# A change to a kernel

A Trainium2 kernel in Tile for eight cores. Each change is traced through the code before it is run; then its result is given, and at the end why.

## The inputs

From the reference program:

~~~python
kernel_name = 'mk_adaln_d1_jaxref_r4_e1a56e'
~~~

The reference program's inputs, by name, type and shape, before any split over the cores:

~~~text
L0_attn_x: bfloat16 [4, 2048, 256]
L0_attn_w_qkv: bfloat16 [256, 768]
L0_attn_w_proj: bfloat16 [256, 256]
L0_attn_b_proj: bfloat16 [256]
L0_ffn_gate_w: bfloat16 [8, 256]
L0_ffn_w_gate: bfloat16 [8, 256, 352]
L0_ffn_w_up: bfloat16 [8, 256, 352]
L0_ffn_w_down: bfloat16 [8, 352, 256]
L0_ffn_sw_gate: bfloat16 [256, 704]
L0_ffn_sw_up: bfloat16 [256, 704]
L0_ffn_sw_down: bfloat16 [704, 256]
L0_c: bfloat16 [4, 256]
L0_wmod: bfloat16 [256, 1536]
~~~

## The kernel

This version passes the check below.

~~~python
import numpy as np
import concourse.bass as bass
import concourse.tile as tile
from concourse import mybir
BF = mybir.dt.bfloat16
F32 = mybir.dt.float32
I32 = mybir.dt.int32
A = mybir.ActivationFunctionType
OP = mybir.AluOpType
AX = mybir.AxisListType
S, D, H, HD = 2048, 256, 16, 16
E, F, FS = 8, 352, 704
NF = 28
EF = E * F
EPS = 1e-5
SAFE = 60.0
def input_shard_spec():
    b = ("core_a", "core_b")
    return {"L0_attn_x": (b, None, None), "L0_c": (b, None)}
def _tables():
    import ml_dtypes
    bf = ml_dtypes.bfloat16
    inv = 1.0 / 10000.0 ** (np.arange(0, HD, 2, dtype=np.float32) / HD)
    p = np.arange(128)
    ropek = np.zeros((2, 128, 16, 3, 8), np.float32)
    ropeq = np.zeros((2, 128, 8, 3, 8), np.float32)
    mask = np.zeros((2, 128, 64), np.float32)
    nmask = np.zeros((2, 128, 2, 4, 128), np.float32)
    for c in range(2):
        for b in range(16):
            own = p < 64
            pos = 128 * b + 2 * (p % 64) + np.where(own, c, 1 - c)
            a = pos[:, None].astype(np.float32) * inv[None]
            ropek[c, :, b, 0], ropek[c, :, b, 1], ropek[c, :, b, 2] = np.cos(a), np.sin(a), -np.sin(a)
        for i in range(8):
            a = (256 * i + 2 * p + c)[:, None].astype(np.float32) * inv[None]
            ropeq[c, :, i, 0], ropeq[c, :, i, 1], ropeq[c, :, i, 2] = np.cos(a), np.sin(a), -np.sin(a)
        kpos = 2 * (p % 64) + np.where(p < 64, c, 1 - c)
        qpos = 2 * np.arange(64) + c
        mask[c] = np.where(kpos[:, None] <= qpos[None, :], 3e38, 0.0)
        for t in range(2):
            for b in range(4):
                qp = 256 * t + 2 * p + c
                nmask[c, :, t, b] = np.where(128 * b + kpos[None, :] <= qp[:, None], 0.0, -1e30)
    ropeq *= 0.25
    ident = np.eye(128, dtype=np.float32)
    tri = np.zeros((128, 8, 8), np.float32)
    for e in range(8):
        tri[:, e, :e] = 1.0
    return dict(
        ropek=ropek.reshape(2, 128, -1).astype(bf),
        ropeq=ropeq.reshape(2, 128, -1).astype(bf),
        mask=mask.astype(bf),
        nmask=nmask.reshape(2, 128, -1).astype(bf),
        identb=ident.astype(bf),
        identf=ident,
        tri=tri.reshape(128, 64),
    )
def kernel(tc, ins, outs):
    nc = tc.nc
    out = outs[0]
    T = {k: nc.inline_tensor(v, name=f"tbl_{k}") for k, v in _tables().items()}
    x, cvec, wmod_d = ins["L0_attn_x"], ins["L0_c"], ins["L0_wmod"]
    par = nc.sync.partition_id() % 2
    cdram = nc.dram_tensor("cdram", [5, 8, 256], BF)
    from contextlib import ExitStack
    with ExitStack() as st:
        con = st.enter_context(tc.sbuf_pool(name="con", bufs=1))
        wk = st.enter_context(tc.sbuf_pool(name="wk", bufs=2))
        ppool = st.enter_context(tc.sbuf_pool(name="pp", bufs=3))
        ps = st.enter_context(tc.psum_pool(name="ps", bufs=1))
        ET = mybir.EngineType
        GROUPS = [(0, 1), (2, 3), (4, 5), (6,), (7,)]
        pending = []
        def drain(keep=0):
            while len(pending) > keep:
                pending.pop(0)()
        def work(shape, dt=F32, name="work"):
            drain(2)
            return ps.tile(shape, dt, name=name, tag="work", bufs=3)
        identb = con.tile([128, 128], BF, name="identb")
        identf = con.tile([128, 128], F32, name="identf")
        xo = con.tile([128, 8, D], BF, name="xo")
        xt = con.tile([128, 8, D], BF, name="xt")
        xv = x[:, :, :].rearrange("o (i p two) d -> two p (o i) d", p=128, two=2)
        other = 1 - par
        def load_x(G):
            nc.sync.dma_start(out=xo[:, 2 * G:2 * G + 2, :], in_=xv[bass.ds(par, 1), :, 2 * G:2 * G + 2, :].squeeze(0))
            nc.sync.dma_start(out=xt[:, 2 * G:2 * G + 2, :], in_=xv[bass.ds(other, 1), :, 2 * G:2 * G + 2, :].squeeze(0))
        cT = con.tile([128, 2], BF, name="cT")
        wmod = con.tile([128, 2, 6 * D], BF, name="wmod", tag="wm")
        wmv = wmod_d[:, :].rearrange("(k p) n -> p k n", p=128)
        wqkv = con.tile([128, 2, 768], BF, name="wqkv")
        ropek = con.tile([128, 16, 3, 8], BF, name="ropek")
        ropeq = con.tile([128, 8, 3, 8], BF, name="ropeq")
        mask = con.tile([128, 64], BF, name="mask")
        nmask = con.tile([128, 2, 512], BF, name="nmask")
        kmax = con.tile([128, 1], F32, name="kmax")
        wproj = con.tile([128, 2, D], BF, name="wproj")
        bproj = con.tile([128, D], BF, name="bproj")
        gatew = con.tile([8, D], BF, name="gatew")
        tri = con.tile([128, 8, 8], F32, name="tri")
        wg = con.tile([128, 2, NF * 128], BF, name="wg")
        wu = con.tile([128, 2, NF * 128], BF, name="wu")
        wd = con.tile([128, NF, D], BF, name="wd")
        mhalf = con.tile([128, 4], F32, name="mhalf")
        th = con.tile([128, 2], F32, name="th")
        sc = con.tile([128, 2], BF, name="sc")
        modv = con.tile([128, 8], F32, name="modv")
        def load_early():
            load_x(0)
            with nc.allow_non_contiguous_dma(reason="256 elements"):
                nc.scalar.dma_start(out=cT[:], in_=cvec[0, :].rearrange("(k p) -> p k", p=128))
            nc.scalar.dma_start(out=wmod[:, :, 0:512], in_=wmv[:, :, 0:512])
            nc.scalar.dma_start(out=identb[:], in_=T["identb"][:, :])
            nc.scalar.dma_start(out=identf[:], in_=T["identf"][:, :])
            nc.sync.dma_start(out=wqkv[:], in_=ins["L0_attn_w_qkv"][:, :].rearrange("(k p) n -> p k n", p=128))
            nc.sync.dma_start(out=ropek[:].rearrange("p a b c -> p (a b c)"), in_=T["ropek"][bass.ds(par, 1), :, :].squeeze(0))
            nc.sync.dma_start(out=ropeq[:].rearrange("p a b c -> p (a b c)"), in_=T["ropeq"][bass.ds(par, 1), :, :].squeeze(0))
            nc.sync.dma_start(out=mask[:], in_=T["mask"][bass.ds(par, 1), :, :].squeeze(0))
            load_x(1)
            nc.sync.dma_start(out=wmod[:, :, 512:], in_=wmv[:, :, 512:])
            for G in range(2, 4):
                load_x(G)
            nc.sync.dma_start(out=nmask[:].rearrange("p a b -> p (a b)"), in_=T["nmask"][bass.ds(par, 1), :, :].squeeze(0))
            nc.sync.dma_start(out=wproj[:], in_=ins["L0_attn_w_proj"][:, :].rearrange("(k p) n -> p k n", p=128))
            nc.sync.dma_start(out=bproj[:], in_=ins["L0_attn_b_proj"][:].unsqueeze(0).to_broadcast([128, D]))
            nc.sync.dma_start(out=gatew[:], in_=ins["L0_ffn_gate_w"][:, :])
            nc.sync.dma_start(out=tri[:].rearrange("p a b -> p (a b)"), in_=T["tri"][:, :])
            for w, en, sn in ((wg, "L0_ffn_w_gate", "L0_ffn_sw_gate"), (wu, "L0_ffn_w_up", "L0_ffn_sw_up")):
                nc.sync.dma_start(out=w[:, :, EF:EF + FS], in_=ins[sn][:, :].rearrange("(k p) f -> p k f", p=128))
                for k in range(2):
                    nc.sync.dma_start(
                        out=w[:, k, 0:EF].rearrange("p (e f) -> p e f", e=E),
                        in_=ins[en][:, k * 128:(k + 1) * 128, :].rearrange("e p f -> p e f"),
                    )
            nc.sync.dma_start(
                out=wd[:, 0:22, :], in_=ins["L0_ffn_w_down"][:, :, :].rearrange("e f d -> (e f) d").rearrange("(t p) d -> p t d", p=128)
            )
            nc.sync.dma_start(out=wd[:, 22:27, :], in_=ins["L0_ffn_sw_down"][0:640, :].rearrange("(t p) d -> p t d", p=128))
            for w in (wg, wu):
                nc.gpsimd.memset(w[:, :, 27 * 128 + 64:], 0.0)
            nc.gpsimd.memset(wd[64:128, 27, :], 0.0)
            nc.sync.dma_start(out=wd[0:64, 27, :], in_=ins["L0_ffn_sw_down"][640:704, :])
        def mod_cols(dst, blocks):
            pm = work([128, 512], name="pm")
            for n, blk in enumerate(blocks):
                for k in range(2):
                    nc.tensor.matmul(pm[:, n:n + 1], lhsT=wmod[:, k, blk * 128:(blk + 1) * 128], rhs=sc[:, k:k + 1],
                                     start=(n == 0 and k == 0), stop=(k == 1), skip_group_check=True)
            nc.vector.tensor_copy(modv[:, dst:dst + 2], pm[:, 0:2])
            nc.vector.tensor_scalar_add(modv[:, dst + 2:dst + 4], pm[:, 2:4], 1.0)
        def mod_first():
            nc.scalar.activation(th[:], cT[:], A.Tanh, scale=0.5)
            nc.vector.tensor_scalar(out=th[:], in0=th[:], scalar1=0.5, scalar2=0.5, op0=OP.mult, op1=OP.add)
            nc.vector.tensor_tensor(out=sc[:], in0=th[:], in1=cT[:], op=OP.mult)
            mod_cols(0, (0, 1, 2, 3))
        qpad = [con.tile([128, 2, H, 32], BF, name=f"qpad{G}") for G in range(2)]
        kpad = [con.tile([128, 4, H, 32], BF, name=f"kpad{G}") for G in range(2)]
        KT = con.tile([128, 4, S], BF, name="KT")
        QT = con.tile([128, 4, 1024], BF, name="QT")
        V = [con.tile([128, 4, H, 32], BF, name=f"V{G}") for G in range(4)]
        def vpad(G):
            nc.gpsimd.memset(V[G][:, :, :, 16:32], 0.0)
            nc.gpsimd.memset(V[G][:, :, :, 16:17], 1.0)
        preps, posts, bulk = [], [], []
        def pads(G):
            nc.gpsimd.memset(kpad[G][:, :, :, 16:32], 0.0)
            nc.gpsimd.memset(kpad[G][:, :, :, 16:17], 1.0)
            nc.gpsimd.memset(qpad[G][:, :, :, 16:32], 0.0)
        gab = con.tile([128, 2, D], F32, name="gab")
        bg = con.tile([128, D], F32, name="bg")
        gT = con.tile([128, 2, 8], F32, name="gT")
        def setup2():
            mod_cols(4, (6, 7, 8, 9))
            yield 250
            pg = work([128, 2, D], name="pg")
            for k in range(2):
                for n, blk in enumerate((2, 5)):
                    nc.tensor.matmul(pg[:, n, :], lhsT=sc[:, k:k + 1].to_broadcast([128, 128]), rhs=wmod[:, k, blk * D:(blk + 1) * D],
                                     start=(n == 0 and k == 0), stop=(k == 1), skip_group_check=True)
            sgn = wk.tile([128, 2, D], F32, name="sgn", tag="f2k", bufs=2)
            mag = wk.tile([128, 2, D], F32, name="mag", tag="f2k", bufs=2)
            nc.vector.tensor_scalar(out=sgn[:], in0=pg[:], scalar1=0.0, scalar2=2.0, op0=OP.is_ge, op1=OP.mult)
            nc.scalar.activation(mag[:], pg[:], A.Abs)
            nc.gpsimd.tensor_scalar_max(mag[:], mag[:], 0.25)
            yield 500
            nc.vector.scalar_tensor_tensor(out=gab[:], in0=sgn[:], scalar=-1.0, in1=mag[:], op0=OP.add, op1=OP.mult)
            yield 260
            nc.gpsimd.tensor_scalar_mul(gab[:, 1, :], gab[:, 1, :], 0.5)
            for k in range(2):
                nc.gpsimd.tensor_tensor(out=wproj[:, k, :], in0=wproj[:, k, :], in1=gab[:, 0, :], op=OP.mult)
            yield 260
            nc.gpsimd.tensor_tensor(out=bg[:], in0=bproj[:], in1=gab[:, 0, :], op=OP.mult)
            yield 260
            for G in (2, 3):
                vpad(G)
                yield 260
            pgt = work([128, 2, 8], BF, name="pgt")
            for k in range(2):
                nc.tensor.transpose(pgt[:, k, :], gatew[:, k * 128:(k + 1) * 128], identb[0:8, 0:8])
            nc.vector.tensor_copy(gT[:], pgt[:])
            yield 100
        def ln_stats(tiles, tag):
            n = len(tiles)
            mv = wk.tile([128, n, 2], F32, name=f"mv_{tag}")
            for j, t in enumerate(tiles):
                s6 = wk.tile([128, 6], F32, name=f"s6_{tag}", bufs=4)
                nc.vector.bn_stats(s6[:], t)
                nc.vector.bn_aggr(mv[:, j, :], s6[:])
            rs = wk.tile([128, n], F32, name=f"rs_{tag}")
            nc.vector.tensor_scalar_add(rs[:], mv[:, :, 1], EPS)
            nc.gpsimd.tensor_tensor(out=rs[:], in0=rs[:], in1=mhalf[:, 0:n], op=OP.pow)
            return mv, rs
        def prep(G):
            act = G < 3
            srcs = [xo[:, 2 * G, :], xo[:, 2 * G + 1, :], xt[:, 2 * G, :], xt[:, 2 * G + 1, :]]
            mv, rs = ln_stats(srcs, "a")
            xn = wk.tile([128, 4, D], BF, name="xn", tag="xn")
            yield 0
            for j in range(4):
                nc.vector.tensor_scalar(out=xn[:, j, :], in0=srcs[j], scalar1=mv[:, j, 0:1], scalar2=rs[:, j:j + 1], op0=OP.subtract, op1=OP.mult)
            yield 0
            hT = wk.tile([128, 2, 4, 128], BF, name="hT", bufs=1)
            for k in range(2):
                pt = work([128, 4, 128], BF, name="pt")
                for j in range(4):
                    nc.tensor.transpose(pt[:, j, :], xn[:, j, k * 128:(k + 1) * 128], identb[:])
                for par_ in range(2):
                    o_ = hT[:, k, :, par_ * 64:(par_ + 1) * 64]
                    i_ = pt[:, 2 * par_:2 * par_ + 2, :].rearrange("p i (a r) -> p (i a) r", a=2)
                    if par_ and act:
                        nc.scalar.activation(o_, i_, A.Identity, scale=modv[:, 2 + k:3 + k], bias=modv[:, k:k + 1])
                    else:
                        nc.vector.tensor_scalar(out=o_, in0=i_, scalar1=modv[:, 2 + k:3 + k], scalar2=modv[:, k:k + 1], op0=OP.mult, op1=OP.add)
                yield 300
            hTo = wk.tile([128, 2, 256], BF, name="hTo", bufs=1)
            nc.vector.tensor_copy(hTo[:].rearrange("p k (b r) -> p k b r", r=64), hT[:, :, :, 0:64])
            nrm = wk.tile([128, 6, H], F32, name="nrm", bufs=1)
            mxs = wk.tile([128, 1], F32, name="mxs")
            sqk = wk.tile([128, 4, H, 16], BF, name="sqk", tag="xn")
            sqq = wk.tile([128, 2, H, 16], BF, name="sqq", bufs=1)
            def rope(dst, ps_, tab, sq):
                if act:
                    raw = wk.tile([128, 256], BF, name="raw", bufs=3)
                    nc.scalar.copy(raw[:], ps_)
                    nc.scalar.activation(sq, ps_.rearrange("p (h d) -> p h d", h=H), A.Square)
                    ps_ = raw[:]
                src = ps_.rearrange("p (h t d) -> p h t d", h=H, t=2)
                t1 = wk.tile([128, H, 2, 8], BF, name="t1")
                t2 = wk.tile([128, H, 2, 8], BF, name="t2")
                nc.vector.tensor_tensor(out=t1[:].rearrange("p h t d -> p (h t) d"), in0=src.rearrange("p h t d -> p (h t) d"),
                                        in1=tab[:, 0:1, :].to_broadcast([128, 2 * H, 8]), op=OP.mult)
                nc.vector.tensor_tensor(out=t2[:, :, 0, :], in0=src[:, :, 1, :], in1=tab[:, 2:3, :].to_broadcast([128, H, 8]), op=OP.mult)
                nc.vector.tensor_tensor(out=t2[:, :, 1, :], in0=src[:, :, 0, :], in1=tab[:, 1:2, :].to_broadcast([128, H, 8]), op=OP.mult)
                nc.gpsimd.tensor_tensor(out=dst, in0=t1[:].rearrange("p h t d -> p h (t d)"), in1=t2[:].rearrange("p h t d -> p h (t d)"), op=OP.add)
            for b in range(4):
                pk = work([128, 512], name="pk")
                for k in range(2):
                    nc.tensor.matmul(pk[:], lhsT=hT[:, k, b, :], rhs=wqkv[:, k, 256:768], start=(k == 0), stop=(k == 1))
                rope(kpad[G % 2][:, b, :, 0:16], pk[:, 0:256], ropek[:, 4 * G + b, :, :], sqk[:, b])
                if act:
                    nc.vector.tensor_reduce(out=nrm[:, b, :], in_=sqk[:, b], axis=AX.X, op=OP.add)
                if act:
                    nc.scalar.copy(V[G][:, b, :, 0:16], pk[:, 256:512].rearrange("p (h d) -> p h d", h=H))
                else:
                    nc.vector.tensor_copy(V[G][:, b, :, 0:16], pk[:, 256:512].rearrange("p (h d) -> p h d", h=H))
                yield 430
            for t in range(2):
                pq = work([128, 256], name="pq")
                for k in range(2):
                    nc.tensor.matmul(pq[:], lhsT=hTo[:, k, t * 128:(t + 1) * 128], rhs=wqkv[:, k, 0:256], start=(k == 0), stop=(k == 1))
                rope(qpad[G % 2][:, t, :, 0:16], pq[:], ropeq[:, 2 * G + t, :, :], sqq[:, t])
                if act:
                    nc.vector.tensor_reduce(out=nrm[:, 4 + t, :], in_=sqq[:, t], axis=AX.X, op=OP.add)
                yield 220
            if not act:
                kp, qp = kpad[G % 2], qpad[G % 2]
                nc.gpsimd.tensor_tensor(out=sqk[:], in0=kp[:, :, :, 0:16], in1=kp[:, :, :, 0:16], op=OP.mult)
                nc.gpsimd.tensor_tensor(out=sqq[:], in0=qp[:, :, :, 0:16], in1=qp[:, :, :, 0:16], op=OP.mult)
            for b2 in range(2):
                pt = work([128, 4, 256], BF, name="ptk")
                for g in range(4):
                    for b in range(2):
                        nc.tensor.transpose(pt[:, g, b * 128:(b + 1) * 128], kpad[G % 2][:, 2 * b2 + b, 4 * g:4 * g + 4, :].rearrange("p h d -> p (h d)"), identb[:])
                d_ = KT[:, :, G * 512 + b2 * 256:G * 512 + (b2 + 1) * 256]
                if act and b2:
                    nc.scalar.copy(d_, pt[:])
                else:
                    nc.vector.tensor_copy(d_, pt[:])
                yield 430
            pt = work([128, 4, 256], BF, name="ptq")
            for g in range(4):
                for t in range(2):
                    nc.tensor.transpose(pt[:, g, t * 128:(t + 1) * 128], qpad[G % 2][:, t, 4 * g:4 * g + 4, :].rearrange("p h d -> p (h d)"), identb[:])
            nc.vector.tensor_copy(QT[:, :, G * 256:(G + 1) * 256], pt[:])
            if not act:
                nc.vector.tensor_reduce(out=nrm[:, 0:4, :], in_=sqk[:], axis=AX.X, op=OP.add)
                nc.vector.tensor_reduce(out=nrm[:, 4:6, :], in_=sqq[:], axis=AX.X, op=OP.add)
                nc.vector.tensor_scalar_mul(nrm[:, 4:6, :], nrm[:, 4:6, :], 16.0)
            nc.vector.tensor_reduce(out=mxs[:], in_=nrm[:].rearrange("p b h -> p (b h)"), axis=AX.X, op=OP.max)
            if G:
                nc.vector.tensor_tensor(out=mxs[:], in0=mxs[:], in1=kmax[:], op=OP.max)
            nc.vector.tensor_copy(kmax[:], mxs[:])
            yield 430
            if G:
                yield 0
            pm = work([1, 128], name="pmx")
            nc.tensor.transpose(pm[:], mxs[:], identf[:])
            m2 = wk.tile([1, 1], F32, name="m2")
            nc.vector.tensor_reduce(out=m2[:], in_=pm[:], axis=AX.X, op=OP.max)
            fl = wk.tile([1, 1], I32, name="fl")
            nc.vector.tensor_scalar(out=fl[:], in0=m2[:], scalar1=4 * SAFE, scalar2=None, op0=OP.is_gt)
            yield 60
            if G:
                yield 0
            flag = nc.values_load(fl[0:1, 0:1], engines=(ET.PE, ET.DVE), min_val=0, max_val=1)
            drain()
            with tc.If(flag > 0):
                shift(G)
        def shift(G):
            qp = qpad[G % 2]
            m = wk.tile([128, 2, H, 4], F32, name="rmax", bufs=1)
            for t in range(2):
                for g in range(4):
                    for c in range(G + 1):
                        s2 = [ps.tile([128, 2, 512], F32, name="s", tag="s", bufs=2) for _ in range(2)]
                        s_ = [s2[j // 2][:, j % 2, :] for j in range(4)]
                        for j in range(4):
                            nc.tensor.matmul(s_[j], lhsT=QT[32 * j:32 * j + 32, g, (2 * G + t) * 128:(2 * G + t + 1) * 128],
                                             rhs=KT[32 * j:32 * j + 32, g, c * 512:(c + 1) * 512], start=True, stop=True)
                            if c == G:
                                nc.vector.tensor_tensor(out=s_[j], in0=s_[j], in1=nmask[:, t, :], op=OP.add)
                            nc.vector.tensor_reduce(out=m[:, t, 4 * g + j, c:c + 1], in_=s_[j], axis=AX.X, op=OP.max)
            mr = wk.tile([128, 2 * H], F32, name="mr", bufs=1)
            nc.vector.tensor_reduce(out=mr[:], in_=m[:, :, :, 0:G + 1].rearrange("p t h c -> p (t h) c"), axis=AX.X, op=OP.max)
            for t in range(2):
                nc.vector.tensor_scalar_mul(qp[:, t, :, 16], mr[:, t * H:(t + 1) * H], -1.0)
            pt = work([128, 4, 256], BF, name="ptq")
            for g in range(4):
                for t in range(2):
                    nc.tensor.transpose(pt[:, g, t * 128:(t + 1) * 128], qp[:, t, 4 * g:4 * g + 4, :].rearrange("p h d -> p (h d)"), identb[:])
            nc.vector.tensor_copy(QT[:, :, G * 256:(G + 1) * 256], pt[:])
            nc.vector.memset(qp[:, :, :, 16:17], 0.0)
        def units(grp):
            tiles = GROUPS[grp]
            G = tiles[0] // 2
            nt = len(tiles)
            Q0 = tiles[0] * 128
            O = wk.tile([128, 2, D], BF, name="O")
            res = []
            def pair(gp):
                env = {}
                def score(s, g, c0, blk, q0, n):
                    for j in range(4):
                        nc.tensor.matmul(s[j // 2][:, j % 2, c0:c0 + n], lhsT=KT[32 * j:32 * j + 32, g, blk * 128:(blk + 1) * 128],
                                         rhs=QT[32 * j:32 * j + 32, g, q0:q0 + n], start=True, stop=True, skip_group_check=True)
                def banks():
                    return [ps.tile([128, 2, 512], F32, name="s", tag="s", bufs=2) for _ in range(2)]
                def av_blocks(P, parts):
                    if "av" not in env:
                        env["av"] = ps.tile([128, 2, 256], F32, name="av", tag="av", bufs=1)
                        env["seen"] = set()
                    for g, c0, blk, q, n in parts:
                        for j in range(4):
                            nc.tensor.matmul(env["av"][32 * j:32 * j + 32, g % 2, q:q + n], lhsT=V[blk // 4][:, blk % 4, 4 * g + j, :],
                                             rhs=P[:, j, c0:c0 + n], start=j not in env["seen"], stop=False, skip_group_check=True)
                            env["seen"].add(j)
                def full(parts):
                    d = {}
                    n = nt * 128
                    def qk():
                        d["s"] = banks()
                        for i, (g, blk) in enumerate(parts):
                            score(d["s"], g, i * n, blk, Q0, n)
                        d["P"] = ppool.tile([128, 4, 512], BF, name="P")
                    def ex(j):
                        nc.scalar.activation(d["P"][:, 2 * j:2 * j + 2, :], d["s"][j][:], A.Exp)
                    def av():
                        av_blocks(d["P"], [(g, i * n, blk, 0, n) for i, (g, blk) in enumerate(parts)])
                    return qk, ex, None, av
                def mul_mask(v):
                    m = mask[:].unsqueeze(1).unsqueeze(1).to_broadcast([128, v.shape[1], v.shape[2], 64])
                    nc.vector.tensor_tensor(out=v, in0=v, in1=m, op=OP.min)
                def diag1(g):
                    d = {}
                    def qk():
                        d["s"] = s = banks()
                        score(s, g, 0, 4 * G + 1, Q0 + 64, 192)
                        score(s, g, 192, 4 * G, Q0, 256)
                        d["P"] = ppool.tile([128, 4, 512], BF, name="P")
                    def ex(j):
                        nc.scalar.activation(d["P"][:, 2 * j:2 * j + 2, 0:448], d["s"][j][:, :, 0:448], A.Exp)
                    def fix():
                        mul_mask(d["P"][:, :, 0:384].rearrange("p j (b c) -> p j b c", b=2)[:, :, :, 0:64])
                    def av():
                        av_blocks(d["P"], [(g, 0, 4 * G + 1, 64, 192), (g, 192, 4 * G, 0, 256)])
                    return qk, ex, fix, av
                def diag2(ti, q):
                    d = {}
                    A_ = 2 * ti
                    def qk():
                        d["s"] = s = banks()
                        for g in (0, 1):
                            score(s, 2 * gp + g, 192 * g, A_ + 1, ti * 128 + 64, 64)
                            score(s, 2 * gp + g, 192 * g + 64, A_, ti * 128, 128)
                        d["P"] = ppool.tile([128, 4, 512], BF, name="P")
                    def ex(j):
                        nc.scalar.activation(d["P"][:, 2 * j:2 * j + 2, 0:384], d["s"][j][:, :, 0:384], A.Exp)
                    def fix():
                        for g in (0, 1):
                            mul_mask(d["P"][:, :, 192 * g:192 * g + 128].rearrange("p j (b c) -> p j b c", b=2))
                    def av():
                        av_blocks(d["P"], [z for g in (0, 1) for z in ((2 * gp + g, 192 * g, A_ + 1, q + 64, 64), (2 * gp + g, 192 * g + 64, A_, q, 128))])
                        N = nt * 128
                        oT = wk.tile([128, 2, 256], BF, name="oT")
                        nc.vector.tensor_copy(oT[:, :, 0:N], env["av"][:, :, 0:N])
                        def norm():
                            yield 0
                            pn = work([128, 2, 2, 4, 32], BF, name="pn")
                            for t in range(nt):
                                for g in (0, 1):
                                    nc.tensor.transpose(pn[:, t, g, :, :].rearrange("p h d -> p (h d)"), oT[:, g, t * 128:(t + 1) * 128], identb[:])
                            rec = wk.tile([128, 2, 8, 1], F32, name="rec")
                            pv = pn[:].rearrange("p t g h d -> p t (g h) d")
                            nc.vector.reciprocal(rec[:, 0:nt], pv[:, 0:nt, :, 16:17])
                            nc.vector.tensor_tensor(out=O[:, 0:nt, 128 * gp:128 * gp + 128].rearrange("p t (h d) -> p t h d", h=8),
                                                    in0=pv[:, 0:nt, :, 0:16], in1=rec[:, 0:nt].to_broadcast([128, nt, 8, 16]), op=OP.mult)
                            yield 250
                        posts.append(norm())
                    return qk, ex, fix, av
                g0, g1 = 2 * gp, 2 * gp + 1
                if nt == 2:
                    for g in (g0, g1):
                        for u in range(2 * G):
                            res.append(full([(g, 2 * u), (g, 2 * u + 1)]))
                    res.append(diag1(g0))
                    res.append(diag1(g1))
                    res.append(diag2(tiles[1], 128))
                else:
                    nb = 2 * tiles[0]
                    for g in (g0, g1):
                        for u in range(nb // 4):
                            res.append(full([(g, 4 * u + i) for i in range(4)]))
                    if nb % 4:
                        res.append(full([(g, nb - 2 + i) for g in (g0, g1) for i in range(2)]))
                    res.append(diag2(tiles[0], 0))
            pair(0)
            pair(1)
            return O, res
        sink = {}
        def post(grp, O):
            tiles = GROUPS[grp]
            nt = len(tiles)
            N = nt * 128
            last = grp == len(GROUPS) - 1
            OT = wk.tile([128, 2, 256], BF, name="OT")
            pt = work([128, 2, 256], BF, name="po")
            for k in range(2):
                for t in range(nt):
                    nc.tensor.transpose(pt[:, k, t * 128:(t + 1) * 128], O[:, t, k * 128:(k + 1) * 128], identb[:])
            nc.vector.tensor_copy(OT[:, :, 0:N], pt[:, :, 0:N])
            xb = wk.tile([128, 2, D], F32, name="xb", bufs=1)
            for t in range(nt):
                nc.gpsimd.tensor_tensor(out=xb[:, t, :], in0=xo[:, tiles[t], :], in1=bg[:], op=OP.add)
            yield 250
            pp_ = work([128, 2, 256], name="pp")
            for t in range(nt):
                for k in range(2):
                    nc.tensor.matmul(pp_[:, t, :], lhsT=OT[:, k, t * 128:(t + 1) * 128], rhs=wproj[:, k, :], start=(t == 0 and k == 0), stop=(k == 1), skip_group_check=True)
            x1 = wk.tile([128, nt, D], F32, name=f"x1_{nt}")
            nc.vector.tensor_tensor(out=x1[:, 0:nt], in0=pp_[:, 0:nt], in1=xb[:, 0:nt], op=OP.add)
            mv, rs = ln_stats([x1[:, t, :] for t in range(nt)], f"b{nt}")
            yield 430
            xn = wk.tile([128, 2, D], F32, name="xn2", tag="f2k", bufs=2)
            for t in range(nt):
                nc.vector.tensor_scalar(out=xn[:, t, :], in0=x1[:, t, :], scalar1=mv[:, t, 0:1], scalar2=rs[:, t:t + 1], op0=OP.subtract, op1=OP.mult)
            yield 0
            if not last:
                yield 0
            pt = work([128, 2, 256], name="px")
            for k in range(2):
                for t in range(nt):
                    nc.tensor.transpose(pt[:, k, t * 128:(t + 1) * 128], xn[:, t, k * 128:(k + 1) * 128], identf[:])
            h32 = wk.tile([128, 2, 256], F32, name="h32", tag="f2k", bufs=2)
            c0 = 128 if last else 0
            hb = sink[grp - 1]["hb"] if last else wk.tile([128, 2, 256], BF, name="hb")
            for k in range(2):
                nc.vector.tensor_scalar(out=h32[:, k, 0:N], in0=pt[:, k, 0:N], scalar1=modv[:, 6 + k:7 + k], scalar2=modv[:, 4 + k:5 + k], op0=OP.mult, op1=OP.add)
            if last:
                nc.vector.tensor_copy(hb[:, :, c0:c0 + N], h32[:, :, 0:N])
            else:
                nc.gpsimd.tensor_copy(hb[:, :, 0:N], h32[:, :, 0:N])
            sink[grp] = d = dict(x1=x1, hb=hb)
            if nt == 2:
                bulk.append(ffn(grp))
            yield 430
            pl = work([128, 2, 8], name="pl")
            for t in range(nt):
                for k in range(2):
                    nc.tensor.matmul(pl[:, t, :], lhsT=h32[:, k, t * 128:(t + 1) * 128], rhs=gT[:, k, :], start=(t == 0 and k == 0), stop=(k == 1), skip_group_check=True)
            mx = wk.tile([128, 2], F32, name="mx")[:, 0:nt]
            nc.vector.tensor_reduce(out=mx, in_=pl[:, 0:nt], axis=AX.X, op=OP.max)
            lg = wk.tile([128, 2, 8], F32, name="lg")[:, 0:nt]
            nc.vector.tensor_tensor(out=lg, in0=pl[:, 0:nt], in1=mx.unsqueeze(2).to_broadcast([128, nt, 8]), op=OP.subtract)
            yield 100
            nc.scalar.activation(lg, lg, A.Exp)
            sm = wk.tile([128, 2], F32, name="sm")[:, 0:nt]
            nc.vector.tensor_reduce(out=sm, in_=lg, axis=AX.X, op=OP.add)
            nc.vector.reciprocal(sm, sm)
            pr = wk.tile([128, 2, 8], F32, name="pr")[:, 0:nt]
            nc.vector.tensor_tensor(out=pr, in0=lg, in1=sm.unsqueeze(2).to_broadcast([128, nt, 8]), op=OP.mult)
            cnt = wk.tile([128, 2, 8], F32, name="cnt")[:, 0:nt]
            gt = wk.tile([128, 2, 8, 8], F32, name="gt", bufs=1)[:, 0:nt]
            eq = wk.tile([128, 2, 8, 8], F32, name="eq", bufs=1)[:, 0:nt]
            oth = pr.unsqueeze(2).to_broadcast([128, nt, 8, 8])
            me = pr.unsqueeze(3).to_broadcast([128, nt, 8, 8])
            nc.vector.tensor_tensor(out=gt, in0=oth, in1=me, op=OP.is_gt)
            nc.vector.tensor_tensor(out=eq, in0=oth, in1=me, op=OP.is_equal)
            nc.vector.tensor_tensor(out=eq, in0=eq, in1=tri[:].unsqueeze(1).to_broadcast([128, nt, 8, 8]), op=OP.mult)
            nc.vector.tensor_tensor(out=gt, in0=gt, in1=eq, op=OP.add)
            nc.vector.tensor_reduce(out=cnt, in_=gt, axis=AX.X, op=OP.add)
            yield 0
            cw = wk.tile([128, 2, 8], F32, name="cw")
            nc.vector.scalar_tensor_tensor(out=cw[:, 0:nt], in0=cnt, scalar=1.5, in1=pr, op0=OP.is_lt, op1=OP.mult)
            nc.vector.tensor_reduce(out=sm, in_=cw[:, 0:nt], axis=AX.X, op=OP.add)
            nc.vector.tensor_scalar(out=sm, in0=sm, scalar1=1e-20, scalar2=0.4, op0=OP.add, op1=OP.mult)
            nc.vector.reciprocal(sm, sm)
            nc.vector.tensor_tensor(out=cw[:, 0:nt], in0=cw[:, 0:nt], in1=sm.unsqueeze(2).to_broadcast([128, nt, 8]), op=OP.mult)
            yield 0
            if not last:
                yield 0
            pc = work([8, 256], name="pc")
            for t in range(nt):
                nc.tensor.transpose(pc[:, t * 128:(t + 1) * 128], cw[:, t, :], identf[:])
            cb = wk.tile([8, 256], BF, name="cb")
            nc.vector.tensor_copy(cb[:, 0:N], pc[:, 0:N])
            yield 150
            Cb = sink[grp - 1]["Cb"] if last else wk.tile([128, E, 256], BF, name="Cb", bufs=2)
            if last:
                for e4 in range(2):
                    pb = work([128, 4, 128], name="pb")
                    for i in range(4):
                        e = 4 * e4 + i
                        nc.tensor.matmul(pb[:, i, :], lhsT=identb[0:8, e:e + 1].to_broadcast([8, 128]), rhs=cb[:, 0:N], start=(i == 0), stop=True, skip_group_check=True)
                    nc.scalar.copy(Cb[:, 4 * e4:4 * e4 + 4, c0:c0 + N], pb[:])
                    yield 220
            else:
                nc.sync.dma_start(out=cdram[grp, :, 0:N], in_=cb[:, 0:N])
                nc.sync.dma_start(out=Cb[:, :, 0:N], in_=cdram[grp, :, 0:N].unsqueeze(0).to_broadcast([128, E, N]))
                yield 0
                yield 0
            d["Cb"] = Cb
        hF = con.tile([128, NF, 256], BF, name="hF")
        hs = con.tile([128, E, 2, 256], BF, name="hs")
        FORD = list(range(22, 28)) + list(range(22))
        def segs(f):
            r = f * 128
            while r < (f + 1) * 128:
                e = r // F
                r2 = min((e + 1) * F, (f + 1) * 128)
                if r - f * 128 == 32:
                    r2 = min(r2, r + 32)
                yield e, r - f * 128, r2 - f * 128
                r = r2
        def gu_mm(gu, fs, N, hb):
            two = gu.shape[-1] == 512
            for i, f in enumerate(fs):
                c = slice(i * N, (i + 1) * N)
                for k in range(2):
                    nc.tensor.matmul(gu[:, 0, c], lhsT=wg[:, k, f * 128:(f + 1) * 128], rhs=hb[:, k, 0:N], start=i == 0 and k == 0, stop=(k == 1), skip_group_check=True)
                for k in range(2):
                    for e, a0, a1 in (segs(f) if f < 22 else [(None, 0, 128)]):
                        nc.tensor.matmul(gu[a0:a1, 1, c], lhsT=wu[:, k, f * 128 + a0:f * 128 + a1], rhs=hb[:, k, 0:N] if e is None else hs[:, e, k, 0:N],
                                         start=two and i == 0 and k == 0, stop=(k == 1), skip_group_check=True)
        def gu_act(gu, fs, N, copy_u=False):
            n = 128
            W = N * len(fs)
            if copy_u:
                P = ppool.tile([128, 4, 512], BF, name="P")
                tt, uc, aa = P[:, 0], P[:, 1], P[:, 2]
            else:
                tt = wk.tile([128, 256], BF, name="tt", bufs=3)
                aa = wk.tile([128, 256], BF, name="aa", bufs=3)
            nc.scalar.activation(tt[0:n, 0:W], gu[0:n, 0, 0:W], A.Tanh, scale=0.5)
            u = gu[0:n, 1, 0:W]
            if copy_u:
                nc.scalar.copy(uc[0:n, 0:W], u)
                u = uc[0:n, 0:W]
            nc.vector.scalar_tensor_tensor(out=aa[0:n, 0:W], in0=tt[0:n, 0:W], scalar=1.0, in1=gu[0:n, 0, 0:W], op0=OP.add, op1=OP.mult)
            m = len(fs)
            nc.vector.tensor_tensor(out=hF[0:n, fs[0]:fs[0] + m, 0:N], in0=aa[0:n, 0:W].rearrange("p (m n) -> p m n", m=m),
                                    in1=u.rearrange("p (m n) -> p m n", m=m), op=OP.mult)
        def down(y, f, t, first, stop):
            nc.tensor.matmul(y, lhsT=hF[:, f, t * 128:(t + 1) * 128], rhs=wd[:, f, :], start=first, stop=stop, skip_group_check=True)
        def scale_h(e, N, hb, Cb, eng):
            eng.tensor_tensor(out=hs[:, e, :, 0:N], in0=hb[:, :, 0:N], in1=Cb[:, e:e + 1, 0:N].to_broadcast([128, 2, N]), op=OP.mult)
        def finish_o(o, y, x1, t, tx, eng):
            yg = wk.tile([128, D], F32, name="yg")
            nc.vector.tensor_tensor(out=yg[:], in0=y, in1=gab[:, 1, :], op=OP.mult)
            eng.tensor_tensor(out=o[:, t, :], in0=yg[:], in1=x1[:, tx, :], op=OP.add)
        later = []
        tail = []
        def ffn(grp):
            nt = len(GROUPS[grp])
            N = nt * 128
            d = sink[grp]
            x1, hb = d["x1"], d["hb"]
            e = 0
            yield None
            yield None
            for i, fs in enumerate((f,) for f in FORD):
                if fs[0] == 0:
                    while "Cb" not in d:
                        yield None
                    while e < 2:
                        scale_h(e, N, hb, d["Cb"], nc.gpsimd)
                        e += 1
                    yield None
                while fs[0] < 22 and e < min(8, (fs[-1] * 128 + 127) // F + 2):
                    scale_h(e, N, hb, d["Cb"], nc.gpsimd)
                    e += 1
                gu = work([128, 2, 256], name="gu")
                gu_mm(gu, fs, N, hb)
                pending.append(lambda gu=gu, fs=fs: gu_act(gu, fs, N))
                yield 430
            yield None
            drain()
            o = wk.tile([128, 2, D], BF, name="o")
            for t in range(nt):
                y = work([128, 256], name="y")
                for i, f in enumerate(FORD):
                    down(y[:], f, t, i == 0, i == NF - 1)
                    if i % 4 == 3:
                        yield 430
                finish_o(o, y[:], x1, t, t, nc.gpsimd)
            later.append([3, lambda: send(GROUPS[grp], o)])
        every = con.tile([128, 8, 2, D], BF, name="every", tag="wm")
        ov = out[:, :, :].rearrange("b (i p two) d -> p b two i d", p=128, two=2)
        def send(tiles, o):
            last = tiles[-1] == 7
            with tc.collective(replica_groups=[list(range(8))], shared_outs=[every[:]], sems=1) as cc:
                (recv,) = cc.sems
                ev = every[:].rearrange("p r t d -> p r (t d)")
                cc.remote_dma_broadcast_einops(ev, o[:].rearrange("p t d -> p (t d)"), remote_sem=recv, repeat="R p f -> S p R f")
                cc.wait_inc(recv, 16, acquire=[every[:]])
            for r in range(8):
                (nc.scalar if last and r % 2 else nc.sync).dma_start(
                    out=ov[:, r // 2, r % 2, tiles[0]:tiles[0] + 2, :], in_=every[:, r, :, :])
        def ffn_tail():
            N = 256
            da, db = sink[3], sink[4]
            hb, Cb = da["hb"], da["Cb"]
            o = wk.tile([128, 2, D], BF, name="o")
            lag = []
            y = work([128, 2, 256], name="y")
            e = 0
            def downs(fs, stop=False):
                for f in fs:
                    for t in range(2):
                        down(y[:, t, :], f, t, f == 24 and t == 0, stop and f == fs[-1])
            for i, f in enumerate([24, 26] + list(range(0, 24, 2))):
                fs = (f, f + 1)
                if i == 2:
                    while "Cb" not in db:
                        yield 0
                while i > 1 and e < min(8, (2 * i + 2) * 128 // F + 1):
                    scale_h(e, N, hb, Cb, nc.vector if e < 3 else nc.gpsimd)
                    e += 1
                gu = ps.tile([128, 2, 512], F32, name="gul", tag="s", bufs=2)
                gu_mm(gu, fs, N, hb)
                gu_act(gu, fs, N, True)
                lag.append(fs)
                if len(lag) > 2:
                    downs(lag.pop(0))
                yield 430
            downs(lag[0])
            downs(lag[1], True)
            for t, d in enumerate((da, db)):
                finish_o(o, y[:, t, :], d["x1"], t, 0, nc.vector)
            send((6, 7), o)
        def run(gen):
            for _ in gen:
                pass
        credit = [0.0]
        SLOT = 1400
        def pull(q):
            while q:
                try:
                    return next(q[0])
                except StopIteration:
                    q.pop(0)
            return None
        def slot(n_prep=1):
            for it in list(later):
                it[0] -= 1
                if it[0] <= 0:
                    later.remove(it)
                    it[1]()
            credit[0] = min(credit[0] + SLOT, SLOT)
            for q in (preps,) * n_prep + (posts,):
                c = pull(q)
                if c is not None:
                    credit[0] -= c
            n = 0
            while credit[0] > 0 and n < 3 and len(pending) < 2:
                c = pull(bulk)
                if c is None:
                    break
                credit[0] -= c
                n += 1
        with tc.manual_schedule(engines={ET.PE, ET.Activation, ET.DVE, ET.Pool}):
            load_early()
            nc.gpsimd.memset(mhalf[:], -0.5)
            nc.scalar.activation(th[:], mhalf[:, 0:2], A.Tanh)
            pads(0)
            vpad(0)
            p0, p1 = prep(0), prep(1)
            next(p0)
            mod_first()
            pads(1)
            vpad(1)
            for _ in range(3):
                next(p0)
            next(p1)
            for c in p0:
                if c == 60:
                    next(p1)
            preps.append(p1)
            waiting, late = [], []
            for grp in range(len(GROUPS)):
                O, us = units(grp)
                def start_post(grp=grp, O=O):
                    posts.append(post(grp, O))
                for i, (qk, ex, fix, av) in enumerate(us):
                    if grp == 0 and i == 3:
                        bulk.append(setup2())
                    qk()
                    drain()
                    if late:
                        late.pop()()
                    for j in range(2):
                        ex(j)
                    if fix:
                        late.append(fix)
                    if len(waiting) > 1:
                        waiting.pop(0)()
                    slot((3, 3, 3, 2, 1, 1)[i] if grp == 0 else 2 - i % 2 if grp == 1 else 1)
                    done = av
                    if i == len(us) - 1:
                        def done(av=av, sp=start_post):
                            av()
                            sp()
                    waiting.append(done)
                while preps:
                    drain()
                    slot()
                if grp < 2:
                    preps.append(prep(grp + 2))
            while late:
                late.pop()()
            while waiting:
                waiting.pop(0)()
            while len(posts) > 1:
                drain()
                slot()
            rest = posts.pop(0)
            while bulk:
                drain()
                next(rest, None)
                pull(bulk)
                pull(bulk)
            drain()
            for it in later:
                it[1]()
            while len(GROUPS) - 1 not in sink:
                next(rest)
            for _ in ffn_tail():
                next(rest, None)
~~~

## The check

Each version is built for the chip and then run in the instruction-level simulator with its race detector on. The run must end, and the outputs must be finite and agree with the reference within bounds. A version can fail by a data race, a semaphore race, a deadlock, NaN or inf, wrong values, a read of memory that it has not written, or a refusal by the build. The simulator fills memory that was never written with NaN and refuses most reads of bytes that still belong to an earlier tile. Tile gives a tile its slot at its first write; tiles of one tag take their slots in the order in which the code first writes them, while other ready work may be reordered; a deadlock over slots is found when the kernel is built. The race detector takes semaphore waits and drains, with what follows from them, as order. Queue order serves between TensorE's matmuls and transposes, except in the row-tile case below; on another engine it does not order a compute instruction's write after an earlier compute instruction's read, whatever the distance. It also counts as data races, when nothing orders them, two engines on one PSUM bank and 32-partition quadrant, reads included; two matmuls from different row tiles of one tiling mode into one bank and quadrant; and two Pool instructions in which different Q7 cores both read or both write the same 16 partitions, the cores being counted from each operand's start partition. A wait on an engine's compute instruction covers its earlier compute instructions. Most reads of SBUF or PSUM bytes last written under another tensor's name are refused, padding included.

## Change 1, to the kernel above

~~~diff
--- before.py
+++ after.py
@@ -295,7 +295,9 @@
                     nc.tensor.transpose(pt[:, g, t * 128:(t + 1) * 128], qpad[G % 2][:, t, 4 * g:4 * g + 4, :].rearrange("p h d -> p (h d)"), identb[:])
             nc.vector.tensor_copy(QT[:, :, G * 256:(G + 1) * 256], pt[:])
             if not act:
+                yield 430
                 nc.vector.tensor_reduce(out=nrm[:, 0:4, :], in_=sqk[:], axis=AX.X, op=OP.add)
+                yield 0
                 nc.vector.tensor_reduce(out=nrm[:, 4:6, :], in_=sqq[:], axis=AX.X, op=OP.add)
                 nc.vector.tensor_scalar_mul(nrm[:, 4:6, :], nrm[:, 4:6, :], 16.0)
             nc.vector.tensor_reduce(out=mxs[:], in_=nrm[:].rearrange("p b h -> p (b h)"), axis=AX.X, op=OP.max)
@@ -427,7 +429,7 @@
                             nc.vector.tensor_tensor(out=O[:, 0:nt, 128 * gp:128 * gp + 128].rearrange("p t (h d) -> p t h d", h=8),
                                                     in0=pv[:, 0:nt, :, 0:16], in1=rec[:, 0:nt].to_broadcast([128, nt, 8, 16]), op=OP.mult)
                             yield 250
-                        posts.append(norm())
+                        posts.insert(0, norm())
                     return qk, ex, fix, av
                 g0, g1 = 2 * gp, 2 * gp + 1
                 if nt == 2:
@@ -505,11 +507,15 @@
             nc.vector.tensor_tensor(out=lg, in0=pl[:, 0:nt], in1=mx.unsqueeze(2).to_broadcast([128, nt, 8]), op=OP.subtract)
             yield 100
             nc.scalar.activation(lg, lg, A.Exp)
+            if not last:
+                yield 0
             sm = wk.tile([128, 2], F32, name="sm")[:, 0:nt]
             nc.vector.tensor_reduce(out=sm, in_=lg, axis=AX.X, op=OP.add)
             nc.vector.reciprocal(sm, sm)
             pr = wk.tile([128, 2, 8], F32, name="pr")[:, 0:nt]
             nc.vector.tensor_tensor(out=pr, in0=lg, in1=sm.unsqueeze(2).to_broadcast([128, nt, 8]), op=OP.mult)
+            if not last:
+                yield 0
             cnt = wk.tile([128, 2, 8], F32, name="cnt")[:, 0:nt]
             gt = wk.tile([128, 2, 8, 8], F32, name="gt", bufs=1)[:, 0:nt]
             eq = wk.tile([128, 2, 8, 8], F32, name="eq", bufs=1)[:, 0:nt]
@@ -518,12 +524,16 @@
             nc.vector.tensor_tensor(out=gt, in0=oth, in1=me, op=OP.is_gt)
             nc.vector.tensor_tensor(out=eq, in0=oth, in1=me, op=OP.is_equal)
             nc.vector.tensor_tensor(out=eq, in0=eq, in1=tri[:].unsqueeze(1).to_broadcast([128, nt, 8, 8]), op=OP.mult)
+            if not last:
+                yield 0
             nc.vector.tensor_tensor(out=gt, in0=gt, in1=eq, op=OP.add)
             nc.vector.tensor_reduce(out=cnt, in_=gt, axis=AX.X, op=OP.add)
             yield 0
             cw = wk.tile([128, 2, 8], F32, name="cw")
             nc.vector.scalar_tensor_tensor(out=cw[:, 0:nt], in0=cnt, scalar=1.5, in1=pr, op0=OP.is_lt, op1=OP.mult)
             nc.vector.tensor_reduce(out=sm, in_=cw[:, 0:nt], axis=AX.X, op=OP.add)
+            if not last:
+                yield 0
             nc.vector.tensor_scalar(out=sm, in0=sm, scalar1=1e-20, scalar2=0.4, op0=OP.add, op1=OP.mult)
             nc.vector.reciprocal(sm, sm)
             nc.vector.tensor_tensor(out=cw[:, 0:nt], in0=cw[:, 0:nt], in1=sm.unsqueeze(2).to_broadcast([128, nt, 8]), op=OP.mult)
@@ -573,7 +583,7 @@
                     for e, a0, a1 in (segs(f) if f < 22 else [(None, 0, 128)]):
                         nc.tensor.matmul(gu[a0:a1, 1, c], lhsT=wu[:, k, f * 128 + a0:f * 128 + a1], rhs=hb[:, k, 0:N] if e is None else hs[:, e, k, 0:N],
                                          start=two and i == 0 and k == 0, stop=(k == 1), skip_group_check=True)
-        def gu_act(gu, fs, N, copy_u=False):
+        def gu_act(gu, fs, N, copy_u=False, hF=hF):
             n = 128
             W = N * len(fs)
             if copy_u:
@@ -591,7 +601,7 @@
             m = len(fs)
             nc.vector.tensor_tensor(out=hF[0:n, fs[0]:fs[0] + m, 0:N], in0=aa[0:n, 0:W].rearrange("p (m n) -> p m n", m=m),
                                     in1=u.rearrange("p (m n) -> p m n", m=m), op=OP.mult)
-        def down(y, f, t, first, stop):
+        def down(y, f, t, first, stop, hF=hF):
             nc.tensor.matmul(y, lhsT=hF[:, f, t * 128:(t + 1) * 128], rhs=wd[:, f, :], start=first, stop=stop, skip_group_check=True)
         def scale_h(e, N, hb, Cb, eng):
             eng.tensor_tensor(out=hs[:, e, :, 0:N], in0=hb[:, :, 0:N], in1=Cb[:, e:e + 1, 0:N].to_broadcast([128, 2, N]), op=OP.mult)
@@ -651,26 +661,26 @@
             N = 256
             da, db = sink[3], sink[4]
             hb, Cb = da["hb"], da["Cb"]
+            hK = KT[:].rearrange("p g s -> p (g s)")[:, 0:NF * N].rearrange("p (f n) -> p f n", n=N)
             o = wk.tile([128, 2, D], BF, name="o")
             lag = []
-            y = work([128, 2, 256], name="y")
+            y = None
             e = 0
             def downs(fs, stop=False):
                 for f in fs:
                     for t in range(2):
-                        down(y[:, t, :], f, t, f == 24 and t == 0, stop and f == fs[-1])
+                        down(y[:, t, :], f, t, f == 24 and t == 0, stop and f == fs[-1], hK)
             for i, f in enumerate([24, 26] + list(range(0, 24, 2))):
                 fs = (f, f + 1)
-                if i == 2:
-                    while "Cb" not in db:
-                        yield 0
                 while i > 1 and e < min(8, (2 * i + 2) * 128 // F + 1):
                     scale_h(e, N, hb, Cb, nc.vector if e < 3 else nc.gpsimd)
                     e += 1
                 gu = ps.tile([128, 2, 512], F32, name="gul", tag="s", bufs=2)
                 gu_mm(gu, fs, N, hb)
-                gu_act(gu, fs, N, True)
+                gu_act(gu, fs, N, True, hK)
                 lag.append(fs)
+                if i == 2:
+                    y = work([128, 2, 256], name="y")
                 if len(lag) > 2:
                     downs(lag.pop(0))
                 yield 430
@@ -760,20 +770,28 @@
             while late:
                 late.pop()()
             while waiting:
+                drain()
                 waiting.pop(0)()
-            while len(posts) > 1:
+                pull(posts)
+                pull(bulk)
+            while len(GROUPS) - 1 not in sink:
                 drain()
-                slot()
-            rest = posts.pop(0)
+                pull(posts)
+                pull(bulk)
+            last = ffn_tail()
+            for _ in range(2):
+                drain()
+                next(last)
+                pull(posts)
+                pull(bulk)
+            while "Cb" not in sink[len(GROUPS) - 1]:
+                drain()
+                pull(posts)
+                pull(bulk)
             while bulk:
                 drain()
-                next(rest, None)
-                pull(bulk)
                 pull(bulk)
             drain()
             for it in later:
                 it[1]()
-            while len(GROUPS) - 1 not in sink:
-                next(rest)
-            for _ in ffn_tail():
-                next(rest, None)
+            run(last)
~~~

### Trace

1. Hunks in order.
- `prep(3)` (the only one with `act` false) gets `yield 430` and `yield 0` around the two `nrm` reductions. Buffers: `sqk`, `sqq`, `nrm`.
- `posts.insert(0, norm())` replaces the append. Buffers: `O`, `oT`, a `work` bank.
- `post` gets four `yield 0` when `not last`. Buffers: `lg`, `sm`, `pr`, `cnt`, `gt`, `eq`, `cw`.
- `gu_act` and `down` take `hF` as a parameter.
- `ffn_tail` writes `hK`, a view of `KT`, instead of `hF`. `y` is taken from `work` at `i == 2`, and the wait for `db["Cb"]` leaves the generator.
- The closing loops no longer call `slot()`. They drive posts, bulk and the first two tail steps by hand.

2. Prep. Are `sqk`, `sqq` and `nrm` still alive over the new yields? `sqk` has tag `xn`, bufs 2, and `prep(3)` is the last prep, so no later tile wants its slot. `nrm` is bufs 1, with no later writer. The generator now needs 19 calls. Group 2 has 22 units with one prep call each, so it ends at unit 18. `while preps` would cover any rest before group 3 reads `KT`, `QT` or `V[3]`. At unit 18 `drain()` precedes `tc.If`. The `s` tiles of that unit already have both `ex` reads issued, so `shift` can obtain slots. Closed.

3. Insert at the front. Can `pull` pop the wrong generator? `q.pop(0)` follows `next(q[0])`, and a norm is inserted only from `av`, which runs from `waiting.pop(0)()`, outside `pull`. For the last unit of a group, `av()` inserts the norm before `sp()` appends the post, so `O` is complete before its post reads it. A norm can interrupt a post, but only at a yield. `pt`, `pp_`, `pl` and `pc` each have their last PSUM reader before the next yield, so no post bank is held across one.

4. Post timing matters for slots: does any third tile of a bufs=2 tag get written in code before the first one's last reader? Unit counts are 6, 14, 22, 14, 16. The last `av` of a group runs at unit 1 of the next. A non-last post needs 17 calls: 12 old yields, 4 new, and the end. `hb` and `bulk.append` come at call 5.

5. Post 0 starts at group 1 unit 3, after the norm takes units 1 and 2. Call 5 is unit 7. The next norm takes 8 and 9, and call 9 is unit 13. In group 2, call 10 is unit 0, a norm takes 1 and 2, calls 11 to 17 are units 3 to 9. `Cb` for group 0 is then set, and post 1 begins in that same pull.

6. Post 1: call 2 at unit 10, call 3 at 11, a norm at 12 and 13, call 5 at 15, call 11 at 21. Group 3: call 12 at unit 0, norm at 1 and 2, end at unit 7, where post 2 makes call 1. A norm takes 8 and 9. Post 2's call 2, which writes the third `x1_2`, is unit 10; call 5 is unit 13.

7. ffn(0) sees `Cb` at group 2 unit 9. `len(pending) < 2` allows two `gu` per slot, so the 22 routed blocks take about units 10 to 20. The fourteen down yields come three to a slot, ending near group 3 unit 4. `x1(0)` is finished before unit 10 and `hb(0)` before unit 13. The margin is about five slots. The credit allows two `gu` even beside a prep cost of 430: 1400, 970, 540, 110. Closed.

8. ffn(1) then runs from about group 3 unit 4. `Cb(1)` exists at unit 7, before its routed blocks. It ends near group 4 unit 12. Post 2 ends at group 4 unit 15. Post 3's call 5 falls after the units, so `hb(3)` and `Cb(3)` do not need slots still owed to ffn(1). `O(4)` is first written at group 4 unit 10, while post 2 read `O(2)` at group 3 unit 7. Closed.

9. Setup2 supplies `bg`, `gab`, `gT`. Could post 0 now run ahead of it? Group 0 and group 1 up to unit 7 are scheduled as before, since the first moved norm comes at group 1 unit 8. It only delays post 0's `gT` read from unit 8 to unit 10. Closed.

10. End loops. After `waiting` empties, all scores and `av` matmuls have been written in code. `while len(GROUPS) - 1 not in sink` pulls post 3 to its end, then post 4 to its call 4, so `sink[3]["Cb"]` is set before `ffn_tail` executes `da["Cb"]`. The post 4 half of `hb` is written before `sink[grp] = d`. The first two tail trips, f = 24 and 26, use only `hb`, as `f < 22` is false. Routed trips wait for the loop on `"Cb" not in sink[len(GROUPS) - 1]`, and that loop ends because post 4 is the head of `posts` and sets `d["Cb"]` last.

11. `hK`: 28 * 256 = 7168 elements of 4 * 2048 = 8192, so it fits. Is it a read under another name, or a WAR race with the scores? It is a slice of `KT` itself, with every f written over 128 partitions and 256 columns by `gu_act` before `down` reads it. The writes follow every `score` and `shift` read in code, so Tile's tracking makes the DVE wait on PE. Reason for the view: ffn(2) is still using `hF` during trips 0 and 1, and the two no longer meet.

12. PSUM. `gul` uses tag `s`, two slots of two banks, free after the last `ex`. With 3 banks of `work` and 1 of `av` the total is 8, unchanged. ffn(2) may hold its `y` while post 4 takes `work` banks; in that phase `pending` is empty, so two slots remain and each post bank is freed before a yield. The tail `y` is taken at `i == 2`, after `while bulk` has finished. `downs` is first called when `lag` has three entries, also at `i == 2`, just after `y` is bound. Its first matmul has f = 24, t = 0, with start true. The Trainium skill's PSUM page says this clears the whole bank's bits on the quadrants written, so the t = 1 columns overwrite.

13. `hs` is shared with ffn(2), but tail `scale_h` needs `i > 1`, after bulk is drained; Tile orders DVE or Pool writes after PE reads. The `P` slots of `ppool` are free, since every `av` precedes.

14. `later`: without `slot()`, the send of ffn(2) waits for the final loop. Tag `o` has two slots. `o(0)` was sent in group 3, so `o(2)` finds a slot, and the tail's `o` is first written after both sends. `every` is reused through the collective and its tracked reads, in the same send order on all cores. No cycle appears.

15. Forecast: a pass. The riskiest access is the `hK` write over `KT` while other work is open. It is closed by `last = ffn_tail()` standing after the loop that empties `waiting`, with `hK` being a view of the tracked tile. The remaining doubt lies in the hand count of slot timing.

Verdict before the run: it passes the check (chance of passing: 85 in 100).

### Result

The version passed the check.

## Why change 1 passed

A near version deadlocked:

~~~text
concourse.bass_interp.DeadlockException: Deadlock detected!
Tile oT_4839 (needed by I-4840, InstTensorCopy from kernel.py::419) is waiting for a slot of tag 'oT' (without tag= or offset=, a tile's tag is its name) of pool 'wk' (bufs=2); all of that tag's slots are held by oT_3942, oT_4407.
Tile av_4862 (needed by I-4863, InstMatmult from kernel.py::368) is waiting for a slot of tag 'av' (without tag= or offset=, a tile's tag is its name) of pool 'ps' (bufs=1); all of that tag's slots are held by av_4460.
If the tiles on a line above must be live at the same time, raise bufs= for their tag or give some of them another tag.
[cut]
~~~

From that version to this one:

~~~diff
--- before.py
+++ after.py
@@ -430,5 +430,5 @@
                                                     in0=pv[:, 0:nt, :, 0:16], in1=rec[:, 0:nt].to_broadcast([128, nt, 8, 16]), op=OP.mult)
                             yield 250
-                        posts.append(norm())
+                        posts.insert(0, norm())
                     return qk, ex, fix, av
                 g0, g1 = 2 * gp, 2 * gp + 1
~~~

The tightest place is `oT`, `bufs=2` by the pool default. Each diag2 `av` writes one, and only the transposes in that pair's `norm()` read and free it. Those come in the norm's second call, after its `yield 0`. `pull` serves only `q[0]`, so a norm behind a post waits for the post's remaining calls, and the four added `yield 0` make those 17.

The near version differs only in `posts.append(norm())`. Counted by hand, post 2 then starts at group 3 unit 7 and ends at group 4 unit 9. Group 3's two norms sit behind it. Group 4's first diag2 `av` runs at that unit 9, before `slot()`, and writes a third `oT`.

The message fits: `oT_4839` finds both slots held by `oT_3942` and `oT_4407`, likely group 3's pairs. `av_4862` waits behind `av_4460`, likely because the copy that frees it is the one blocked. The check's text says that tiles of a tag are first written in code order, but that other ready work may be reordered, so being later in code is not enough. Here PE is listed in `tc.manual_schedule`, and the norm's transposes come in unit 10's `slot()`, after unit 10's `av`, whose first matmul is the one that waits for `av_4862`. The transposes that would free `oT_3942` stand behind that matmul, so the slot cannot come.

With `posts.insert(0, norm())`, a norm takes that slot and the next one, and its transposes precede the second-next `oT` write.

The trace in hindsight. The forecast was right. Steps 4 to 6 carry the schedule that decides it: 17 calls per post, norms at the front taking two slots each. But step 3 examined the insert only for popping order, `O` and the post's PSUM banks, and no step counted `oT`, the tag that the near version exhausts. Step 15 therefore named `hK` over `KT` as the riskiest access. The pass settles the doubt about hand-counted slot timing for the printed schedule; it settles nothing about the chip.

To carry over. When yields are added to generators served from one queue, count for each tile tag whether the generator that frees a tile gets its freeing call before code writes the tile that needs that slot.
